# A change to a kernel

A Trainium2 kernel in Tile for eight cores. Each change is traced through the code before it is run; then its result is given, and at the end why.

## The inputs

From the reference program:

~~~python
kernel_name = 'mk_sandwich_d1_jaxref_r4_667b44'
~~~

The reference program's inputs, by name, type and shape, before any split over the cores:

~~~text
L0_attn_x: bfloat16 [2, 2048, 256]
L0_attn_Wq: bfloat16 [1024, 256]
L0_attn_Wk: bfloat16 [1024, 256]
L0_attn_Wv: bfloat16 [1024, 256]
L0_attn_Wa: bfloat16 [1024, 256]
L0_attn_ba: bfloat16 [1024]
L0_attn_Wb: bfloat16 [16, 256]
L0_attn_bb: bfloat16 [16]
L0_attn_Wg: bfloat16 [16, 256]
L0_attn_bg: bfloat16 [16]
L0_attn_WaR: bfloat16 [1024, 256]
L0_attn_baR: bfloat16 [1024]
L0_attn_Wo: bfloat16 [256, 1024]
L0_attn_ln_w: bfloat16 [256]
L0_attn_ln_b: bfloat16 [256]
L0_ffn_router_w: bfloat16 [64, 256]
L0_ffn_e_bias: bfloat16 [64]
L0_ffn_Wg: bfloat16 [64, 256, 128]
L0_ffn_Wu: bfloat16 [64, 256, 128]
L0_ffn_Wd: bfloat16 [64, 128, 256]
L0_ffn_SWg: bfloat16 [256, 256]
L0_ffn_SWu: bfloat16 [256, 256]
L0_ffn_SWd: bfloat16 [256, 256]
~~~

## The kernel

This version passes the check below. Parts that the changes do not touch are left out, as marked.

~~~python
import numpy as np
import ml_dtypes
import concourse.bass as bass
from concourse import mybir
from concourse.kernels.custom_comms.mesh import tile_mesh_alltoall_device, tile_mesh_allgather_device
AF = mybir.ActivationFunctionType
ALU = mybir.AluOpType
F32 = mybir.dt.float32
BF = mybir.dt.bfloat16
PSUM = bass.MemoryType.PSUM
DRAM = bass.MemoryType.DRAM
GROUPS = [list(range(8))]
C = 64
NB = 4
NC = 8
ORD = [(0, 0), (1, 1), (0, 1), (1, 0)]
def input_shard_spec():
    g = ("core_b", "hbm")
    return {
        "L0_attn_Wq": (g, None), "L0_attn_Wk": (g, None), "L0_attn_Wv": (g, None),
        "L0_attn_Wa": (g, None), "L0_attn_WaR": (g, None),
        "L0_attn_ba": (g,), "L0_attn_baR": (g,),
        "L0_attn_Wb": (g, None), "L0_attn_Wg": (g, None),
        "L0_attn_bb": (g,), "L0_attn_bg": (g,),
    }
def _consts():
# ... lines 27 to 29 left out
    cols["itile"] = np.tile((p[:, None] % 64 == np.arange(64)[None, :]).astype(float), (1, 8))
# ... lines 31 to 35 left out
    for l in range(6):
# ... lines 37 to 39 left out
        blk = ((s // (2 * m)) == (c // m)) & (((s // m) % 2) == 1)
        one = (np.where(s == tt, 1.0, 0.0) - blk)
        ym.append(np.tile(one, (1, 4)))
    cols["ymask"] = np.concatenate(ym, 1)
    same = (p[:, None] // 64) == (p[None, :] // 64)
    S, T = (p % 64)[:, None], (p % 64)[None, :]
# ... lines 46 to 48 left out
    for s_ in range(2):
# ... lines 50 to 62 left out
def kernel(tc, ins, outs):
    nc = tc.nc
    A = lambda n: (lambda t: t[tuple(slice(None) for _ in t.shape)])(ins["L0_attn_" + n])
# ... lines 66 to 72 left out
    V, S, G, T = nc.vector, nc.scalar, nc.gpsimd, nc.tensor
    NOSYNC = mybir.DependencyInfo(mybir.DependencyClass.NoSync, mybir.DependencyReason.DATA)
    EXPT = {"pl": None}
    def act(o, i, f, **kw):
        r = S.activation(o, i, f, **kw)
        if EXPT["pl"] is not None:
            tc.add_manual_dep(r.ins, EXPT["pl"].ins.name, NOSYNC, reason="table set")
        return r
    def mm(o, l, r, start=True, stop=True, **kw):
        T.matmul(o, l, r, start=start, stop=stop, **kw)
    from contextlib import ExitStack
    es = ExitStack()
    with es:
        cp = es.enter_context(tc.tile_pool(name="const", bufs=1))
        wp = es.enter_context(tc.tile_pool(name="ffnw", bufs=1))
        pp = es.enter_context(tc.tile_pool(name="persist", bufs=1))
        dp = es.enter_context(tc.tile_pool(name="dram", bufs=1, space=DRAM))
        cst = cp.tile([128, cnp.shape[1]], BF, name="cst")
        nc.sync.dma_start(out=cst[:], in_=c_dram[:, :])
        id32 = cp.tile([128, 128], F32, name="id32")
        nc.scalar.dma_start(out=id32[:], in_=i_dram[:, :])
        K = lambda n: cst[:, coff[n][0]:coff[n][1]]
        ident, itile, lm, lx, sel, xm0, onesbd, ones = [K(n) for n in ("ident", "itile", "lm", "lx", "sel", "xm0", "onesbd", "ones")]
        mask = K("mask")
        ymask = K("ymask")
        epsc = cp.tile([128, 1], F32, name="epsc")
        V.memset(epsc[:], 1e-5)
        S.preload_act_table_set("natural_log_exp_and_others")
        xo = pp.tile([128, NB, 256], BF, name="xo")
        x2 = pp.tile([128, NB, 256], F32, name="x2")
        hTb = pp.tile([128, 2, NB * 128], BF, name="hTb")
        coefT = pp.tile([64, NB * 128], BF, name="coefT")
        woT = pp.tile([128, 8, 256], BF, name="woT")
        rwT = pp.tile([128, 2, 64], F32, name="rwT")
        ebias = pp.tile([128, 64], BF, name="ebias")
        with ExitStack() as at:
            ap_ = at.enter_context(tc.tile_pool(name="attn", bufs=1))
            sp = at.enter_context(tc.tile_pool(name="small", bufs=3))
            psw = at.enter_context(tc.tile_pool(name="psw", bufs=4, space=PSUM))
            psi = at.enter_context(tc.tile_pool(name="psi", bufs=1, space=PSUM))
            psc = at.enter_context(tc.tile_pool(name="psc", bufs=1, space=PSUM))
            def wk(dt=F32):
                return psw.tile([128, 512 if dt == F32 else 1024], dt, name="wk", tag="wk")
            rawst = ExitStack()
            rp = rawst.enter_context(tc.tile_pool(name="raw", bufs=1))
            xin = rp.tile([128, 16, 256], BF, name="xin")
# ... lines 119 to 121 left out
            wraw = rp.tile([128, 5, 2, 256], BF, name="wraw")
            for i, n in enumerate(("Wa", "WaR", "Wq", "Wk", "Wv")):
                nc.scalar.dma_start(out=wraw[:, i, :, :], in_=A(n).rearrange("(o p) d -> p o d", p=128))
            bgraw = rp.tile([8, 256], BF, name="bgraw")
            nc.scalar.dma_start(out=bgraw[0:4, :], in_=A("Wb")[:, :])
            nc.scalar.dma_start(out=bgraw[4:8, :], in_=A("Wg")[:, :])
            brow = ap_.tile([1, 512], BF, name="brow")
            bgb = ap_.tile([8, 1], BF, name="bgb")
            nbg = ap_.tile([8, 1], F32, name="nbg")
# ... lines 131 to 135 left out
            lnwb = ap_.tile([128, 2, 2], BF, name="lnwb")
            nc.scalar.dma_start(out=lnwb[:, 0, :], in_=A("ln_w").rearrange("(k p) -> p k", p=128), )
            nc.scalar.dma_start(out=lnwb[:, 1, :], in_=A("ln_b").rearrange("(k p) -> p k", p=128))
            lnf = ap_.tile([128, 2, 2], F32, name="lnf")
            V.tensor_copy(out=lnf[:], in_=lnwb[:])
            for b in range(2):
                src = x[b, :, :].rearrange("(n r i) d -> r i n d", n=NB, r=8)
                nc.sync.dma_start(out=xo[b * 64:(b + 1) * 64, :, :], in_=src[bass.ds(pid, 1), :, :, :].rearrange("o i n d -> (o i) n d"))
            woraw = rp.tile([128, 2, 1024], BF, name="woraw")
            nc.scalar.dma_start(out=woraw[:], in_=A("Wo").rearrange("(o p) d -> p o d", p=128))
            rwraw = rp.tile([64, 256], BF, name="rwraw")
            nc.scalar.dma_start(out=rwraw[:], in_=Fi("router_w")[:, :])
            nc.scalar.dma_start(out=ebias[:], in_=Fi("e_bias").unsqueeze(0).to_broadcast([128, 64]))
            def load_group(pool, g, eng):
                w3 = pool.tile([128, 3, 8 if g < 8 else 2, 256], BF, name="w3_%d" % g)
                if g < 8:
                    sl = slice(g * 8, g * 8 + 8)
                    eng.dma_start(out=w3[:, 0].rearrange("p e (k i) -> p e k i", k=2), in_=Fi("Wg")[sl].rearrange("e (p k) i -> p e k i", k=2))
                    eng.dma_start(out=w3[:, 1].rearrange("p e (k i) -> p e k i", k=2), in_=Fi("Wu")[sl].rearrange("e (p k) i -> p e k i", k=2))
                    eng.dma_start(out=w3[:, 2], in_=Fi("Wd")[sl].rearrange("e i h -> i e h"))
                else:
                    for m_, n in ((0, "SWg"), (1, "SWu")):
                        for j in range(2):
                            eng.dma_start(out=w3[:, m_, j].rearrange("p (k i) -> p k i", k=2), in_=Fi(n).rearrange("(p k) i -> p k i", k=2)[:, :, j * 128:(j + 1) * 128])
                    eng.dma_start(out=w3[:, 2, 0:2], in_=Fi("SWd").rearrange("(j i) h -> i j h", j=2))
                return w3
            W3 = {}
            for g in (8, 0, 1):
                W3[g] = load_group(wp, g, nc.sync)
            wT = ap_.tile([128, 5, 2, 256], BF, name="wT")
            for i in range(5):
                pt = wk(BF)
                for k in range(2):
                    for o in range(2):
                        T.transpose(pt[:, k * 256 + o * 128:k * 256 + (o + 1) * 128], wraw[:, i, o, k * 128:(k + 1) * 128], ident)
                V.tensor_copy(out=wT[:, i, :, :].rearrange("p a b -> p (a b)"), in_=pt[:, 0:512])
            bgT = ap_.tile([128, 2, 8], BF, name="bgT")
            pt = wk(BF)
            for k in range(2):
                T.transpose(pt[:, k * 8:(k + 1) * 8], bgraw[:, k * 128:(k + 1) * 128], ident[0:8, 0:8])
            V.tensor_copy(out=bgT[:].rearrange("p a b -> p (a b)"), in_=pt[:, 0:16])
            xnT = ap_.tile([128, 2, 2048], BF, name="xnT")
            lall = ap_.tile([128, 16, 512], BF, name="lall")
            lbT = ap_.tile([8, 2048], BF, name="lbT")
            mv = ap_.tile([128, 16, 2], F32, name="mv")
            rs = ap_.tile([128, 16, 4], F32, name="rs")
            def rsqrt(dst, src):
                act(dst, src, AF.Ln, bias=epsc[:])
                return act(dst, dst, AF.Exp, scale=-0.5)
            for i in range(16):
                st = sp.tile([128, 6], F32, name="st")
# ... lines 187 to 193 left out
            def softplus(o, i, **kw):
                r = S.activation(o, i, AF.Softplus, scale=-1.0, **kw)
                tc.add_manual_dep(r.ins, last_exp.ins.name, NOSYNC, reason="table set")
                sps.append(r)
            V.tensor_tensor(rs[:, :, 3], rs[:, :, 2], rs[:, :, 0], ALU.mult)
            for q in range(4):
                xn4 = rp.tile([128, 4, 256], F32, name="xn4", bufs=2)
# ... lines 201 to 221 left out
            for r in sps:
                tc.add_manual_dep(EXPT["pl"].ins, r.ins.name, NOSYNC, reason="table set")
# ... lines 224 to 234 left out
            bp = at.enter_context(tc.tile_pool(name="blk", bufs=2))
            HS = lambda h: slice(h * 64, h * 64 + 64)
            blkd = [dict() for _ in range(NB)]
            NG = 2 * NB + 1
            grp = [dict() for _ in range(NG)]
            def gtile(g, nm, shape, dt, bufs=3):
                if nm not in grp[g]:
                    grp[g][nm] = bp.tile(shape, dt, name="g" + nm, bufs=bufs)
                return grp[g][nm]
            VR = lambda g: gtile(g, "VR", [128, 4, 2, 2, 64], F32, 4)
            ST = lambda g: gtile(g, "ST", [128, 4, 2, 2, 64], BF)
            UU = lambda g: gtile(g, "UU", [128, 4, 2, 2, 64], BF)
            FF = lambda g: gtile(g, "FF", [128, 4, 2, 2], F32, 5)
            def features(g):
                d = grp[g]
                ts0 = g * 256
                pn8 = lambda t: t.rearrange("p a (n t) -> p (a n) t", t=64)
                pm = psw.tile([128, 2, 2, 4], F32, name="wk", tag="wk")
# ... lines 253 to 257 left out
                em = bp.tile([128, 2, 2, 4], F32, name="em")
                act(em[:], pm[:], AF.Exp)
                Em = bp.tile([128, 8, 66], BF, name="Em", bufs=1)
                act(Em[:, :, 1:2], pm[:, :, 0, :].unsqueeze(3), AF.Exp, scale=-1.0)
                d["eend"] = bp.tile([128, 2, 2, 4], F32, name="eend")
                pk = psw.tile([128, 2, 256], F32, name="wk", tag="wk")
# ... lines 264 to 266 left out
                k2 = bp.tile([128, 512], BF, name="k2", bufs=1)
                act(k2[:], pk[:].rearrange("p a t -> p (a t)"), AF.Square)
                pn = wk()
                mm(pn[:], onesbd, k2[:])
                rn = bp.tile([128, 512], F32, name="rn", bufs=1)
                act(rn[:], pn[:], AF.Ln)
                act(rn[:], rn[:], AF.Exp, scale=-0.5)
                kn = bp.tile([128, 512], BF, name="kn", bufs=2)
                V.scalar_tensor_tensor(out=kn[:], in0=rn[:], scalar=1e12, in1=pk[:].rearrange("p a t -> p (a t)"), op0=ALU.min, op1=ALU.mult)
                kn3 = kn[:].rearrange("p (n t) -> p n t", t=64)
                Ep, ER = [], None
                for s_ in range(2):
                    pc = psw.tile([128, 2, 256], F32, name="wk", tag="wk")
                    for p in range(2):
                        for i in range(2):
                            lt = lall[:, 2 * g + i, s_ * 256 + p * 128:s_ * 256 + (p + 1) * 128]
                            mm(pc[:, p, i * 128:(i + 1) * 128], lt, lm, start=(p == 0 and i == 0), stop=False, skip_group_check=True)
                    if s_ == 0:
                        act(Em[:, :, 2:66], pn8(pc[:]), AF.Exp, scale=-1.0)
                    else:
                        ER = bp.tile([128, 512], BF, name="ER", bufs=1)
                        act(ER[:], pc[:].rearrange("p a t -> p (a t)"), AF.Exp, scale=-1.0)
                    act(d["eend"][:, :, s_, :], pc[:].rearrange("p a (n t) -> p a n t", t=64)[:, :, :, 63], AF.Exp, scale=-1.0)
                    for p in range(2):
                        mm(pc[:, p, :], sel[0:8, (s_ * 2 + p) * 128:(s_ * 2 + p + 1) * 128], lbT[:, ts0:ts0 + 256], start=False, stop=True, skip_group_check=True)
                    e = bp.tile([128, 512], BF, name="Ep%d" % s_, bufs=1)
                    act(e[:], pc[:].rearrange("p a t -> p (a t)"), AF.Exp)
                    Ep.append(e)
                FS = d["FS"] = bp.tile([128, 2, 4, 3, 64], BF, name="FS", bufs=4)
                FR = d["FR"] = bp.tile([128, 2, 4, 2, 64], BF, name="FR", bufs=4)
                fs = lambda j: FS[:, :, :, j, :].rearrange("p a n t -> p (a n) t")
                fr = lambda j: FR[:, :, :, j, :].rearrange("p a n t -> p (a n) t")
                ER3 = ER[:].rearrange("p (n t) -> p n t", t=64)
                for s_ in range(2):
                    ki = d["Ki%d" % s_] = bp.tile([128, 2, 256], BF, name="Ki%d" % s_, bufs=2)
                    (V if s_ == 0 else G).tensor_tensor(ki[:].rearrange("p a t -> p (a t)"), kn[:], Ep[s_][:], ALU.mult)
                V.tensor_tensor(fs(0), kn3, Em[:, :, 2:66], ALU.mult)
                V.tensor_tensor(fs(2), kn3, Em[:, :, 1:65], ALU.mult)
                V.tensor_tensor(fr(0), kn3, ER3, ALU.mult)
                pq = psw.tile([128, 2, 256], F32, name="wk", tag="wk")
                for p in range(2):
                    for k in range(2):
                        mm(pq[:, p, :], wT[:, 2, k, p * 128:(p + 1) * 128], xnT[:, k, ts0:ts0 + 256], start=(k == 0), stop=(k == 1))
                V.tensor_tensor(fs(1), pn8(pq[:]), Em[:, :, 2:66], ALU.mult)
                V.tensor_tensor(fr(1), pn8(pq[:]), ER3, ALU.mult)
                f = bp.tile([128, 2, 2, 4], F32, name="f")
                if g == 0:
                    G.tensor_copy(out=f[:, :, :, 0:1], in_=em[:, :, :, 0:1])
                else:
                    G.tensor_tensor(f[:, :, :, 0:1], grp[g - 1]["eend"][:, :, :, 3:4], em[:, :, :, 0:1], ALU.mult)
                G.tensor_tensor(f[:, :, :, 1:4], d["eend"][:, :, :, 0:3], em[:, :, :, 1:4], ALU.mult)
                for s_ in range(2):
                    G.tensor_copy(out=FF(g + s_)[:, :, :, s_], in_=f[:, :, s_, :].rearrange("p a n -> p n a"))
                pts = [psw.tile([128, 2, 4, 64], F32, name="wk", tag="wk") for _ in range(2)]
                for p in range(2):
                    for n in range(4):
                        for s_, h in ORD:
                            mm(pts[s_][HS(h), p, n, :], d["Ki%d" % s_][HS(h), p, n * 64:(n + 1) * 64], ident[HS(h), HS(h)])
                for s_ in range(2):
                    kt = d["KT%d" % s_] = bp.tile([128, 2, 4, 64], BF, name="KT%d" % s_, bufs=4)
                    S.copy(out=kt[:], in_=pts[s_][:])
                pv = psw.tile([128, 4, 2, 64], F32, name="wk", tag="wk")
                for n in range(4):
                    tok = slice(ts0 + n * 64, ts0 + n * 64 + 64)
                    for k in range(2):
                        for h in range(2):
                            rv = wT[:, 4, k, :].rearrange("p (a h i) -> p a h i", a=2, h=2)[:, :, h, :]
                            mm(pv[h * 64:(h + 1) * 64, n, :, :], xnT[:, k, tok], rv, start=(k == 0), stop=(k == 1))
                S.copy(out=VR(g)[:, :, :, 0, :], in_=pv[:])
            def intra(g):
                d = grp[g]
                for p in range(2):
                    d["MS%d" % p] = bp.tile([128, 4, 3, 64], BF, name="MS%d" % p, bufs=3)
                    d["MR%d" % p] = bp.tile([128, 4, 2, 64], BF, name="MR%d" % p, bufs=3)
                for n0 in range(0, 4, 2):
                    pa = [psw.tile([128, 2, 3, 64], F32, name="wk", tag="wk") for _ in range(2)]
                    for n in (n0, n0 + 1):
                        for p, h in ORD:
                            mm(pa[p][HS(h), n - n0, :, :], d["Ki0"][HS(h), p, n * 64:(n + 1) * 64], d["FS"][HS(h), p, n, :, :])
                    for p in range(2):
                        V.tensor_tensor(d["MS%d" % p][:, n0:n0 + 2].rearrange("p n a t -> p n (a t)"), pa[p][:].rearrange("p n a t -> p n (a t)"),
                                        mask.unsqueeze(1).to_broadcast([128, 2, 192]), ALU.mult)
                        bd_ = d["MS%d" % p][:, n0:n0 + 2, 0, :]
                        G.tensor_tensor(bd_, bd_, itile[:, 0:128].rearrange("p (n t) -> p n t", n=2), ALU.add)
                pa = [psw.tile([128, 4, 2, 64], F32, name="wk", tag="wk") for _ in range(2)]
                for n in range(4):
                    for p, h in ORD:
                        mm(pa[p][HS(h), n, :, :], d["Ki1"][HS(h), p, n * 64:(n + 1) * 64], d["FR"][HS(h), p, n, :, :])
                for p in range(2):
                    V.tensor_tensor(d["MR%d" % p][:].rearrange("p n a t -> p n (a t)"), pa[p][:].rearrange("p n a t -> p n (a t)"),
                                    mask[:, 0:128].unsqueeze(1).to_broadcast([128, 4, 128]), ALU.mult)
                    bd_ = d["MR%d" % p][:, :, 0, :]
                    G.tensor_tensor(bd_, bd_, itile[:, 0:256].rearrange("p (n t) -> p n t", n=4), ALU.add)
            yes = {}
            for par in range(2):
                for l in range(1, 6):
                    t_ = ap_.tile([128, 2, 4, 64], BF, name="ye%d%d" % (l, par))
                    G.tensor_copy(out=t_[:].rearrange("p a n t -> p (a n t)"), in_=itile)
                    yes[(l, par)] = t_
            def half_of(v, l, w):
                return v.rearrange("p (q two m) -> p q two m", two=2, m=1 << l)[:, :, w, :]
            ivt = psi.tile([128, 2, 512], F32, name="iv")
            def inverse(g, s_):
                e = grp[g]
                M = [e[("MS%d" if s_ == 0 else "MR%d") % p] for p in range(2)]
                iv = ivt[:, :, s_ * 256:(s_ + 1) * 256]
                ivv = iv.rearrange("p a (k n c) -> p a k n c", k=2, n=4)
                tx = e["TX%d" % s_] = bp.tile([128, 2, 2, 4, 64], BF, name="TX%d" % s_, bufs=3)
                G.tensor_copy(out=tx[:, :, 0].rearrange("p a n t -> p a (n t)"), in_=itile.rearrange("p (a t) -> p a t", a=2))
                for p in range(2):
                    V.tensor_tensor(tx[:, p, 1], M[p][:, :, 0, :], xm0.unsqueeze(1).to_broadcast([128, 4, 64]), ALU.mult)
                for l in range(6):
                    m = 1 << l
                    ye = yes.get((l, (2 * g + s_) % 2))
                    for n in range(4):
                        for p, h in ORD:
                            r = itile[HS(h), 0:64] if l == 0 else tx[HS(h), p, 0, n, :]
                            mm(ivv[HS(h), p, 0, n, :], M[p][HS(h), n, 0, :], half_of(r, l, 0))
                    dst = tx[:, :, 0] if l == 0 else ye[:]
                    yo = dst.rearrange("p a n (q two m) -> p a (n q) two m", two=2, m=m)[:, :, :, 0, :]
                    V.tensor_tensor(yo, iv[:, :, 0:128].rearrange("p a (q m) -> p a q m", m=m),
                                    ymask[:, l * 128:(l + 1) * 128].rearrange("p (q m) -> p q m", m=m).unsqueeze(1).to_broadcast([128, 2, 128 // m, m]), ALU.mult)
                    if l == 0:
                        continue
                    for n in range(4):
                        for p, h in ORD:
                            if l < 5:
                                mm(ivv[HS(h), p, 0, n, :], tx[HS(h), p, 1, n, :], half_of(ye[HS(h), p, n, :], l, 0))
                            mm(ivv[HS(h), p, 1, n, :], ye[HS(h), p, n, :], half_of(tx[HS(h), p, 1, n, :], l, 1))
                    for p in range(2):
                        if l < 5:
                            v = tx[:, p]
                            dst = bass.AP(v.tensor, v.offset, [v.ap[0], [256 + m, 2], [2 * m, 128 // m], [1, m]])
                            S.copy(out=dst, in_=iv[:, p, 0:256].rearrange("p (k q m) -> p k q m", k=2, m=m))
                        else:
                            S.copy(out=tx[:, p, 1].rearrange("p n (two m) -> p n two m", two=2)[:, :, 1, :], in_=iv[:, p, 128:256].rearrange("p (n m) -> p n m", n=4))
            ch = psc.tile([128, 2, 512], F32, name="ch")
            chv = lambda i: ch[:, :, i * 128:(i + 1) * 128].rearrange("p a (s t) -> p a s t", s=2)
            def chain(g):
                sysl = [s_ for s_ in range(2) if 0 <= g - s_ < 2 * NB]
                ss = slice(sysl[0], sysl[-1] + 1)
                ns = len(sysl)
                gd = {s_: grp[g - s_] for s_ in sysl}
                FX = ("FS", "FR")
                st, uu, vr, ff = ST(g), UU(g), VR(g), FF(g)
                for n in range(4):
                    for s_ in sysl:
                        if g == s_ and n == 0:
                            G.memset(st[:, 0, :, s_, :], 0.0)
                    sc_ = [s_ for s_ in sysl if not (g == s_ and n == 0)]
                    if sc_:
                        s2 = slice(sc_[0], sc_[-1] + 1)
                        V.tensor_tensor(st[:, n, :, s2, :], chv(2)[:, :, s2, :], ff[:, n, :, s2].unsqueeze(3).to_broadcast([128, 2, len(sc_), 64]), ALU.mult)
                    for s_ in sysl:
                        for p, h in ORD:
                            mm(ch[HS(h), p, s_ * 64:(s_ + 1) * 64], gd[s_][FX[s_]][HS(h), p, n, 0, :], st[HS(h), n, p, s_, :])
                    rhs = sp.tile([128, 2, 2, 64], BF, name="rhs", bufs=2)
                    V.tensor_tensor(rhs[:, :, ss, :], vr[:, n, :, ss, :], chv(0)[:, :, ss, :], ALU.subtract)
                    for s_ in sysl:
                        for p, h in ORD:
                            mm(ch[HS(h), p, 128 + s_ * 64:128 + (s_ + 1) * 64], gd[s_]["TX%d" % s_][HS(h), p, 1, n, :], rhs[HS(h), p, s_, :])
                    V.tensor_copy(out=uu[:, n, :, ss, :], in_=chv(1)[:, :, ss, :])
                    for s_ in sysl:
                        for p, h in ORD:
                            o_ = ch[HS(h), p, 256 + s_ * 64:256 + (s_ + 1) * 64]
                            mm(o_, ident[HS(h), HS(h)], st[HS(h), n, p, s_, :], start=True, stop=False)
                            mm(o_, gd[s_]["KT%d" % s_][HS(h), p, n, :], uu[HS(h), n, p, s_, :], start=False, stop=True)
                    if n % 2 == 0:
                        continue
                    n0 = n - 1
                    if g < 2 * NB:
                        for nn in (n0, n):
                            for p, h in ORD:
                                o_ = ch[HS(h), p, 384 + (nn - n0) * 64:384 + (nn - n0 + 1) * 64]
                                mm(o_, gd[0]["FS"][HS(h), p, nn, 2, :], st[HS(h), nn, p, 0, :], start=True, stop=False)
                                mm(o_, gd[0]["MS%d" % p][HS(h), nn, 2, :], uu[HS(h), nn, p, 0, :], start=False, stop=True)
                        r1 = sp.tile([128, 2, 2, 64], F32, name="r1", bufs=2)
                        V.tensor_tensor(r1[:], vr[:, n0:n0 + 2, :, 0, :], chv(3).rearrange("p a n t -> p n a t"), ALU.subtract)
                        G.tensor_scalar(out=VR(g + 1)[:, n0:n0 + 2, :, 1, :], in0=r1[:], scalar1=1.0, scalar2=-1.0, op0=ALU.min, op1=ALU.max)
                    if g >= 1:
                        pg_ = grp[g - 1]
                        for nn in (n0, n):
                            for p, h in ORD:
                                o_ = ch[HS(h), p, 384 + (nn - n0) * 64:384 + (nn - n0 + 1) * 64]
                                mm(o_, ST(g - 1)[HS(h), nn, p, 0, :], pg_["FS"][HS(h), p, nn, 1, :], start=True, stop=False)
                                mm(o_, UU(g - 1)[HS(h), nn, p, 0, :], pg_["MS%d" % p][HS(h), nn, 1, :], start=False, stop=False)
                                mm(o_, st[HS(h), nn, p, 1, :], pg_["FR"][HS(h), p, nn, 1, :], start=False, stop=False)
                                mm(o_, uu[HS(h), nn, p, 1, :], pg_["MR%d" % p][HS(h), nn, 1, :], start=False, stop=True)
                        bk, q1 = blkd[(g - 1) // 2], ((g - 1) % 2) * 4 + n0
                        if "send" not in bk:
                            bk["send"] = bp.tile([128, 8, 128], BF, name="send")
                        S.copy(out=bk["send"][:, q1:q1 + 2, :].rearrange("p n (a t) -> p n a t", a=2), in_=chv(3).rearrange("p a n t -> p n a t"))
            def layernorm(dst, src, add=None):
                st = sp.tile([128, 6], F32, name="st")
                m_ = sp.tile([128, 2], F32, name="m_")
                r_ = sp.tile([128, 1], F32, name="r_")
                V.bn_stats(out=st[:], in_=src)
                V.bn_aggr(out=m_[:], in_=st[:])
                rsqrt(r_[:], m_[:, 1:2])
                V.tensor_scalar(out=dst, in0=src, scalar1=m_[:, 0:1], scalar2=r_[:], op0=ALU.subtract, op1=ALU.mult)
            def post(b):
                d = blkd[b]
                rv = d["recv"]
                po = wk()
                for kt in range(8):
                    g, p = kt // 2, kt % 2
                    for bb in range(2):
                        mm(po[bb * 64:(bb + 1) * 64, 0:256], rv[:, 4 * bb + g, p * 64:(p + 1) * 64], woT[:, kt, :], start=(kt == 0), stop=(kt == 7))
                y = sp.tile([128, 256], F32, name="y", bufs=1)
                layernorm(y[:], xo[:, b, :])
                att = sp.tile([128, 256], F32, name="att", bufs=1)
                V.tensor_tensor(att[:], po[:, 0:256], y[:], ALU.add)
                z = att
                layernorm(z[:], att[:])
                V.tensor_tensor(x2[:, b, :], z[:], xo[:, b, :], ALU.add)
                hh = sp.tile([128, 256], F32, name="hh", bufs=1)
# ... lines 483 to 486 left out
                hT = sp.tile([128, 2, 128], F32, name="hT", bufs=1)
# ... lines 488 to 492 left out
                sc = sp.tile([128, 64], F32, name="sc", bufs=1)
# ... lines 494 to 496 left out
                sfc = sp.tile([128, 64], F32, name="sfc", bufs=1)
                V.tensor_tensor(sfc[:], sc[:], ebias[:], ALU.add)
                g8 = sp.tile([128, 8, 8], F32, name="g8", bufs=1)
                for g in range(8):
                    V.max(out=g8[:, g, :], in_=sfc[:, g * 8:(g + 1) * 8])
                gs = sp.tile([128, 8], F32, name="gs")
                V.tensor_tensor(gs[:], g8[:, :, 0], g8[:, :, 1], ALU.add)
                gm = sp.tile([128, 8], F32, name="gm")
                V.max(out=gm[:], in_=gs[:])
                V.memset(gm[:, 4:8], 3.0e38)
                gr = sp.tile([128, 8], F32, name="gr")
                V.match_replace(out=gr[:], in_to_replace=gm[:], in_values=gs[:], imm_value=-3.0e38)
                V.tensor_scalar(out=gr[:], in0=gr[:], scalar1=-2.9e38, scalar2=None, op0=ALU.is_lt)
                msk = sp.tile([128, 64], F32, name="msk", bufs=1)
                V.tensor_tensor(msk[:].rearrange("p (g e) -> p g e", g=8), sfc[:].rearrange("p (g e) -> p g e", g=8),
                                gr[:].unsqueeze(2).to_broadcast([128, 8, 8]), ALU.mult)
                t8 = sp.tile([128, 8], F32, name="t8")
                V.max(out=t8[:], in_=msk[:])
                mr = sp.tile([128, 64], F32, name="mr", bufs=1)
                V.match_replace(out=mr[:], in_to_replace=t8[:], in_values=msk[:], imm_value=-3.0e38)
                w = sp.tile([128, 64], F32, name="w", bufs=1)
                ws = sp.tile([128, 1], F32, name="ws")
                V.scalar_tensor_tensor(out=w[:], in0=mr[:], scalar=-2.9e38, in1=sc[:], op0=ALU.is_lt, op1=ALU.mult, accum_out=ws[:])
                V.tensor_scalar(out=ws[:], in0=ws[:], scalar1=1e-20, scalar2=None, op0=ALU.add)
                V.reciprocal(ws[:], ws[:])
                cf = sp.tile([128, 64], F32, name="cf", bufs=1)
                V.tensor_scalar(out=cf[:], in0=w[:], scalar1=ws[:], scalar2=2.5, op0=ALU.mult, op1=ALU.mult)
                pc = wk()
                T.transpose(pc[0:64, 0:128], cf[:], id32[:])
                V.tensor_copy(out=coefT[:, b * 128:(b + 1) * 128], in_=pc[0:64, 0:128])
            def exchange(b):
                d = blkd[b]
                d["recv"] = bp.tile([128, 8, 128], BF, name="recv", bufs=1)
                tile_mesh_alltoall_device(tc, d["recv"][:], d["send"][:], replica_groups=GROUPS)
            def prep(g):
                features(g)
                intra(g)
                inverse(g, 0)
                inverse(g, 1)
            prep(0)
            prep(1)
            for g in range(NG):
                if g + 2 < 2 * NB:
                    prep(g + 2)
                with tc.high_priority():
                    chain(g)
                if g >= 2 and g % 2 == 0:
                    exchange(g // 2 - 1)
                if g >= 3 and g % 2 == 1:
                    post((g - 3) // 2)
            post(NB - 1)
        with ExitStack() as ft:
            wq = ft.enter_context(tc.tile_pool(name="ffnw2", bufs=1))
            fp = ft.enter_context(tc.tile_pool(name="ffn", bufs=3))
            psg = ft.enter_context(tc.tile_pool(name="psg", bufs=2, space=PSUM))
            psa = ft.enter_context(tc.tile_pool(name="psa", bufs=1, space=PSUM))
            cdram = dp.tile([64, 512], BF, name="cdram")
            nc.sync.dma_start(out=cdram[:], in_=coefT[:])
            acc = [psa.tile([128, 512], F32, name="acc%d" % t) for t in range(4)]
            cb = None
            for g in (2, 3, 4, 5, 6, 7):
                W3[g] = load_group(wq, g, nc.scalar)
            order = [64, 65] + list(range(64))
            for idx, e in enumerate(order):
                if e < 64 and e % 8 == 0:
                    cb = fp.tile([128, 8, 512], BF, name="cb", bufs=2)
                    nc.sync.dma_start(out=cb[:], in_=cdram[e:e + 8, :].unsqueeze(0).to_broadcast([128, 8, 512]))
                pg = psg.tile([128, 512], F32, name="pg")
                pu = psg.tile([128, 512], F32, name="pu")
# ... lines 566 to 569 left out
                sg = fp.tile([128, 512], BF, name="sg")
                S.activation(sg[:], pg[:], AF.Silu)
                if e < 64:
                    sg2 = fp.tile([128, 512], BF, name="sg2")
                    (G if idx % 3 == 0 else V).tensor_tensor(sg2[:], sg[:], cb[:, e % 8, :], ALU.mult)
                else:
                    sg2 = sg
                hm = fp.tile([128, 512], BF, name="hm")
                V.tensor_tensor(hm[:], pu[:], sg2[:], ALU.mult)
                for t in range(4):
                    mm(acc[t][:, 0:256], hm[:, t * 128:(t + 1) * 128], W3[e // 8][:, 2, e % 8, :], start=(idx == 0), stop=(idx == 65))
            res = fp.tile([128, NB, 256], BF, name="res", bufs=1)
            for t in range(4):
                st = fp.tile([128, 6], F32, name="fst")
                m_ = fp.tile([128, 2], F32, name="fm")
                r_ = fp.tile([128, 1], F32, name="fr")
                z = fp.tile([128, 256], F32, name="fz")
# ... lines 587 to 592 left out
            every = fp.tile([128, 8, 1024], BF, name="every", bufs=1)
# ... lines 594 to 599 left out
~~~

## The check

Each version is built for the chip and then run in the instruction-level simulator with its race detector on. The run must end, and the outputs must be finite and agree with the reference within bounds. A version can fail by a data race, a semaphore race, a deadlock, NaN or inf, wrong values, a read of memory that it has not written, or a refusal by the build. The simulator fills memory that was never written with NaN and refuses most reads of bytes that still belong to an earlier tile. Tile gives a tile its slot at its first write; tiles of one tag take their slots in the order in which the code first writes them, while other ready work may be reordered; a deadlock over slots is found when the kernel is built. The race detector takes semaphore waits and drains, with what follows from them, as order. Queue order serves between TensorE's matmuls and transposes, except in the row-tile case below; on another engine it does not order a compute instruction's write after an earlier compute instruction's read, whatever the distance. It also counts as data races, when nothing orders them, two engines on one PSUM bank and 32-partition quadrant, reads included; two matmuls from different row tiles of one tiling mode into one bank and quadrant; and two Pool instructions in which different Q7 cores both read or both write the same 16 partitions, the cores being counted from each operand's start partition. A wait on an engine's compute instruction covers its earlier compute instructions. Most reads of SBUF or PSUM bytes last written under another tensor's name are refused, padding included.

## Change 1, to the kernel above

~~~diff
--- before.py
+++ after.py
@@ -255,6 +255,7 @@
                         for i in range(2):
                             lt = lall[:, 2 * g + i, s_ * 256 + p * 128:s_ * 256 + (p + 1) * 128]
                             mm(pm[:, p, s_, 2 * i:2 * i + 2], lt, lx)
+                yield
                 em = bp.tile([128, 2, 2, 4], F32, name="em")
                 act(em[:], pm[:], AF.Exp)
                 Em = bp.tile([128, 8, 66], BF, name="Em", bufs=1)
@@ -268,6 +269,7 @@
                 act(k2[:], pk[:].rearrange("p a t -> p (a t)"), AF.Square)
                 pn = wk()
                 mm(pn[:], onesbd, k2[:])
+                yield
                 rn = bp.tile([128, 512], F32, name="rn", bufs=1)
                 act(rn[:], pn[:], AF.Ln)
                 act(rn[:], rn[:], AF.Exp, scale=-0.5)
@@ -276,6 +278,7 @@
                 kn3 = kn[:].rearrange("p (n t) -> p n t", t=64)
                 Ep, ER = [], None
                 for s_ in range(2):
+                    yield
                     pc = psw.tile([128, 2, 256], F32, name="wk", tag="wk")
                     for p in range(2):
                         for i in range(2):
@@ -303,6 +306,7 @@
                 V.tensor_tensor(fs(0), kn3, Em[:, :, 2:66], ALU.mult)
                 V.tensor_tensor(fs(2), kn3, Em[:, :, 1:65], ALU.mult)
                 V.tensor_tensor(fr(0), kn3, ER3, ALU.mult)
+                yield
                 pq = psw.tile([128, 2, 256], F32, name="wk", tag="wk")
                 for p in range(2):
                     for k in range(2):
@@ -317,6 +321,7 @@
                 G.tensor_tensor(f[:, :, :, 1:4], d["eend"][:, :, :, 0:3], em[:, :, :, 1:4], ALU.mult)
                 for s_ in range(2):
                     G.tensor_copy(out=FF(g + s_)[:, :, :, s_], in_=f[:, :, s_, :].rearrange("p a n -> p n a"))
+                yield
                 pts = [psw.tile([128, 2, 4, 64], F32, name="wk", tag="wk") for _ in range(2)]
                 for p in range(2):
                     for n in range(4):
@@ -325,6 +330,7 @@
                 for s_ in range(2):
                     kt = d["KT%d" % s_] = bp.tile([128, 2, 4, 64], BF, name="KT%d" % s_, bufs=4)
                     S.copy(out=kt[:], in_=pts[s_][:])
+                yield
                 pv = psw.tile([128, 4, 2, 64], F32, name="wk", tag="wk")
                 for n in range(4):
                     tok = slice(ts0 + n * 64, ts0 + n * 64 + 64)
@@ -336,9 +342,10 @@
             def intra(g):
                 d = grp[g]
                 for p in range(2):
-                    d["MS%d" % p] = bp.tile([128, 4, 3, 64], BF, name="MS%d" % p, bufs=3)
-                    d["MR%d" % p] = bp.tile([128, 4, 2, 64], BF, name="MR%d" % p, bufs=3)
+                    d["MS%d" % p] = bp.tile([128, 4, 3, 64], BF, name="MS%d" % p, bufs=4)
+                    d["MR%d" % p] = bp.tile([128, 4, 2, 64], BF, name="MR%d" % p, bufs=4)
                 for n0 in range(0, 4, 2):
+                    yield
                     pa = [psw.tile([128, 2, 3, 64], F32, name="wk", tag="wk") for _ in range(2)]
                     for n in (n0, n0 + 1):
                         for p, h in ORD:
@@ -348,6 +355,7 @@
                                         mask.unsqueeze(1).to_broadcast([128, 2, 192]), ALU.mult)
                         bd_ = d["MS%d" % p][:, n0:n0 + 2, 0, :]
                         G.tensor_tensor(bd_, bd_, itile[:, 0:128].rearrange("p (n t) -> p n t", n=2), ALU.add)
+                yield
                 pa = [psw.tile([128, 4, 2, 64], F32, name="wk", tag="wk") for _ in range(2)]
                 for n in range(4):
                     for p, h in ORD:
@@ -365,41 +373,48 @@
                     yes[(l, par)] = t_
             def half_of(v, l, w):
                 return v.rearrange("p (q two m) -> p q two m", two=2, m=1 << l)[:, :, w, :]
-            ivt = psi.tile([128, 2, 512], F32, name="iv")
-            def inverse(g, s_):
+            def inverse(g):
                 e = grp[g]
-                M = [e[("MS%d" if s_ == 0 else "MR%d") % p] for p in range(2)]
-                iv = ivt[:, :, s_ * 256:(s_ + 1) * 256]
-                ivv = iv.rearrange("p a (k n c) -> p a k n c", k=2, n=4)
-                tx = e["TX%d" % s_] = bp.tile([128, 2, 2, 4, 64], BF, name="TX%d" % s_, bufs=3)
-                G.tensor_copy(out=tx[:, :, 0].rearrange("p a n t -> p a (n t)"), in_=itile.rearrange("p (a t) -> p a t", a=2))
-                for p in range(2):
-                    V.tensor_tensor(tx[:, p, 1], M[p][:, :, 0, :], xm0.unsqueeze(1).to_broadcast([128, 4, 64]), ALU.mult)
+                M = [[e[("MS%d", "MR%d")[s_] % p] for p in range(2)] for s_ in range(2)]
+                tx = [bp.tile([128, 2, 2, 4, 64], BF, name="TX%d" % s_, bufs=3) for s_ in range(2)]
+                iv = [psi.tile([128, 2, 2, 4, 32], F32, name="iv%d" % s_) for s_ in range(2)]
+                for s_ in range(2):
+                    e["TX%d" % s_] = tx[s_]
+                    G.tensor_copy(out=tx[s_][:, :, 0].rearrange("p a n t -> p a (n t)"), in_=itile.rearrange("p (a t) -> p a t", a=2))
+                    for p in range(2):
+                        V.tensor_tensor(tx[s_][:, p, 1], M[s_][p][:, :, 0, :], xm0.unsqueeze(1).to_broadcast([128, 4, 64]), ALU.mult)
                 for l in range(6):
                     m = 1 << l
-                    ye = yes.get((l, (2 * g + s_) % 2))
-                    for n in range(4):
-                        for p, h in ORD:
-                            r = itile[HS(h), 0:64] if l == 0 else tx[HS(h), p, 0, n, :]
-                            mm(ivv[HS(h), p, 0, n, :], M[p][HS(h), n, 0, :], half_of(r, l, 0))
-                    dst = tx[:, :, 0] if l == 0 else ye[:]
-                    yo = dst.rearrange("p a n (q two m) -> p a (n q) two m", two=2, m=m)[:, :, :, 0, :]
-                    V.tensor_tensor(yo, iv[:, :, 0:128].rearrange("p a (q m) -> p a q m", m=m),
-                                    ymask[:, l * 128:(l + 1) * 128].rearrange("p (q m) -> p q m", m=m).unsqueeze(1).to_broadcast([128, 2, 128 // m, m]), ALU.mult)
+                    ye = [yes.get((l, s_)) for s_ in range(2)]
+                    for p in range(2):
+                        for n in range(4):
+                            for s_, h in ORD:
+                                r = itile[HS(h), 0:64] if l == 0 else tx[s_][HS(h), p, 0, n, :]
+                                mm(iv[s_][HS(h), p, 0, n, :], M[s_][p][HS(h), n, 0, :], half_of(r, l, 0))
+                    for s_ in range(2):
+                        dst = tx[s_][:, :, 0] if l == 0 else ye[s_][:]
+                        yo = dst.rearrange("p a n (q two m) -> p a (n q) two m", two=2, m=m)[:, :, :, 0, :]
+                        V.tensor_tensor(yo, iv[s_][:, :, 0].rearrange("p a n (q m) -> p a (n q) m", m=m),
+                                        ymask[:, l * 128:(l + 1) * 128].rearrange("p (q m) -> p q m", m=m).unsqueeze(1).to_broadcast([128, 2, 128 // m, m]), ALU.mult)
+                    yield
                     if l == 0:
                         continue
-                    for n in range(4):
-                        for p, h in ORD:
+                    for p in range(2):
+                        for n in range(4):
+                            for s_, h in ORD:
+                                if l < 5:
+                                    mm(iv[s_][HS(h), p, 0, n, :], tx[s_][HS(h), p, 1, n, :], half_of(ye[s_][HS(h), p, n, :], l, 0))
+                            for s_, h in ORD:
+                                mm(iv[s_][HS(h), p, 1, n, :], ye[s_][HS(h), p, n, :], half_of(tx[s_][HS(h), p, 1, n, :], l, 1))
+                    for s_ in range(2):
+                        for p in range(2):
                             if l < 5:
-                                mm(ivv[HS(h), p, 0, n, :], tx[HS(h), p, 1, n, :], half_of(ye[HS(h), p, n, :], l, 0))
-                            mm(ivv[HS(h), p, 1, n, :], ye[HS(h), p, n, :], half_of(tx[HS(h), p, 1, n, :], l, 1))
-                    for p in range(2):
-                        if l < 5:
-                            v = tx[:, p]
-                            dst = bass.AP(v.tensor, v.offset, [v.ap[0], [256 + m, 2], [2 * m, 128 // m], [1, m]])
-                            S.copy(out=dst, in_=iv[:, p, 0:256].rearrange("p (k q m) -> p k q m", k=2, m=m))
-                        else:
-                            S.copy(out=tx[:, p, 1].rearrange("p n (two m) -> p n two m", two=2)[:, :, 1, :], in_=iv[:, p, 128:256].rearrange("p (n m) -> p n m", n=4))
+                                v = tx[s_][:, p]
+                                dst = bass.AP(v.tensor, v.offset, [v.ap[0], [256 + m, 2], [2 * m, 128 // m], [1, m]])
+                                S.copy(out=dst, in_=iv[s_][:, p].rearrange("p k n (q m) -> p k (n q) m", m=m))
+                        if l == 5:
+                            S.copy(out=tx[s_][:, :, 1].rearrange("p a n (two m) -> p a n two m", two=2)[:, :, :, 1, :], in_=iv[s_][:, :, 1])
+                    yield
             ch = psc.tile([128, 2, 512], F32, name="ch")
             chv = lambda i: ch[:, :, i * 128:(i + 1) * 128].rearrange("p a (s t) -> p a s t", s=2)
             def chain(g):
@@ -431,31 +446,40 @@
                             o_ = ch[HS(h), p, 256 + s_ * 64:256 + (s_ + 1) * 64]
                             mm(o_, ident[HS(h), HS(h)], st[HS(h), n, p, s_, :], start=True, stop=False)
                             mm(o_, gd[s_]["KT%d" % s_][HS(h), p, n, :], uu[HS(h), n, p, s_, :], start=False, stop=True)
+                    yield
                     if n % 2 == 0:
                         continue
                     n0 = n - 1
                     if g < 2 * NB:
+                        pr = [psw.tile([128, 2, 64], F32, name="wk", tag="wk") for _ in range(2)]
                         for nn in (n0, n):
                             for p, h in ORD:
-                                o_ = ch[HS(h), p, 384 + (nn - n0) * 64:384 + (nn - n0 + 1) * 64]
-                                mm(o_, gd[0]["FS"][HS(h), p, nn, 2, :], st[HS(h), nn, p, 0, :], start=True, stop=False)
-                                mm(o_, gd[0]["MS%d" % p][HS(h), nn, 2, :], uu[HS(h), nn, p, 0, :], start=False, stop=True)
+                                mm(pr[p][HS(h), nn - n0, :], gd[0]["FS"][HS(h), p, nn, 2, :], st[HS(h), nn, p, 0, :], start=True, stop=False)
+                            for p, h in ORD:
+                                mm(pr[p][HS(h), nn - n0, :], gd[0]["MS%d" % p][HS(h), nn, 2, :], uu[HS(h), nn, p, 0, :], start=False, stop=True)
                         r1 = sp.tile([128, 2, 2, 64], F32, name="r1", bufs=2)
-                        V.tensor_tensor(r1[:], vr[:, n0:n0 + 2, :, 0, :], chv(3).rearrange("p a n t -> p n a t"), ALU.subtract)
+                        for p in range(2):
+                            V.tensor_tensor(r1[:, :, p, :], vr[:, n0:n0 + 2, p, 0, :], pr[p][:], ALU.subtract)
                         G.tensor_scalar(out=VR(g + 1)[:, n0:n0 + 2, :, 1, :], in0=r1[:], scalar1=1.0, scalar2=-1.0, op0=ALU.min, op1=ALU.max)
-                    if g >= 1:
-                        pg_ = grp[g - 1]
-                        for nn in (n0, n):
-                            for p, h in ORD:
-                                o_ = ch[HS(h), p, 384 + (nn - n0) * 64:384 + (nn - n0 + 1) * 64]
-                                mm(o_, ST(g - 1)[HS(h), nn, p, 0, :], pg_["FS"][HS(h), p, nn, 1, :], start=True, stop=False)
-                                mm(o_, UU(g - 1)[HS(h), nn, p, 0, :], pg_["MS%d" % p][HS(h), nn, 1, :], start=False, stop=False)
-                                mm(o_, st[HS(h), nn, p, 1, :], pg_["FR"][HS(h), p, nn, 1, :], start=False, stop=False)
-                                mm(o_, uu[HS(h), nn, p, 1, :], pg_["MR%d" % p][HS(h), nn, 1, :], start=False, stop=True)
-                        bk, q1 = blkd[(g - 1) // 2], ((g - 1) % 2) * 4 + n0
-                        if "send" not in bk:
-                            bk["send"] = bp.tile([128, 8, 128], BF, name="send")
-                        S.copy(out=bk["send"][:, q1:q1 + 2, :].rearrange("p n (a t) -> p n a t", a=2), in_=chv(3).rearrange("p a n t -> p n a t"))
+                        yield
+                if g >= 1:
+                    pg_ = grp[g - 1]
+                    po = [psw.tile([128, 4, 64], F32, name="wk", tag="wk") for _ in range(2)]
+                    for nn in range(4):
+                        for p, h in ORD:
+                            mm(po[p][HS(h), nn, :], ST(g - 1)[HS(h), nn, p, 0, :], pg_["FS"][HS(h), p, nn, 1, :], start=True, stop=False)
+                        for p, h in ORD:
+                            mm(po[p][HS(h), nn, :], UU(g - 1)[HS(h), nn, p, 0, :], pg_["MS%d" % p][HS(h), nn, 1, :], start=False, stop=False)
+                        for p, h in ORD:
+                            mm(po[p][HS(h), nn, :], st[HS(h), nn, p, 1, :], pg_["FR"][HS(h), p, nn, 1, :], start=False, stop=False)
+                        for p, h in ORD:
+                            mm(po[p][HS(h), nn, :], uu[HS(h), nn, p, 1, :], pg_["MR%d" % p][HS(h), nn, 1, :], start=False, stop=True)
+                    bk, q1 = blkd[(g - 1) // 2], ((g - 1) % 2) * 4
+                    if "send" not in bk:
+                        bk["send"] = bp.tile([128, 8, 128], BF, name="send")
+                    for p in range(2):
+                        S.copy(out=bk["send"][:, q1:q1 + 4, p * 64:(p + 1) * 64], in_=po[p][:])
+                    yield
             def layernorm(dst, src, add=None):
                 st = sp.tile([128, 6], F32, name="st")
                 m_ = sp.tile([128, 2], F32, name="m_")
@@ -529,17 +553,31 @@
                 d["recv"] = bp.tile([128, 8, 128], BF, name="recv", bufs=1)
                 tile_mesh_alltoall_device(tc, d["recv"][:], d["send"][:], replica_groups=GROUPS)
             def prep(g):
-                features(g)
-                intra(g)
-                inverse(g, 0)
-                inverse(g, 1)
-            prep(0)
-            prep(1)
+                yield from features(g)
+                yield from intra(g)
+                yield from inverse(g)
+            def run(gen):
+                for _ in gen:
+                    pass
+            def merge(a, b):
+                for _ in a:
+                    next(b, None)
+                    next(b, None)
+                    next(b, None)
+                run(b)
+            def chain_hi(g):
+                it = chain(g)
+                while True:
+                    with tc.high_priority():
+                        try:
+                            next(it)
+                        except StopIteration:
+                            return
+                    yield
+            run(prep(0))
+            run(prep(1))
             for g in range(NG):
-                if g + 2 < 2 * NB:
-                    prep(g + 2)
-                with tc.high_priority():
-                    chain(g)
+                merge(chain_hi(g), prep(g + 2) if g + 2 < 2 * NB else iter(()))
                 if g >= 2 and g % 2 == 0:
                     exchange(g // 2 - 1)
                 if g >= 3 and g % 2 == 1:
~~~

### Trace

1. Hunks, in order.
- `features`: seven yields (two by the `s_` loop run twice); "wk" tiles live across some of them.
- `intra`: three yields; MS0, MS1, MR0, MR1 go from 3 to 4 slots.
- `inverse`: both systems in one generator; `ivt` (2 banks) becomes `iv0`, `iv1`.
- `chain`: yields; columns 384–511 of `ch` replaced by "wk" tiles `pr` and `po`; `send` filled four chunks at a time.
- Driver: `merge`, `chain_hi`, `run`.

2. PSUM space. psw has 4 one-bank slots. `iv0` holds 2·2·4·32 = 512 fp32, which is 2 KiB, one bank; `iv1` the same. `ch` has 1024 fp32, two banks. 4 + 2 + 2 = 8, the bank count. Do the two iv names share one slot? `acc%d` with bufs=1 keeps four accumulators live by name, so names make the tags. Fits.

3. The generator order for g = 1. Chain yields: n=0 once, n=1 twice, n=2 once, n=3 twice, after `po` once: 7. Prep yields: 7 + 3 + 1 + 5·2 = 21. After each chain yield `merge` takes three prep segments, so segments 1–3 follow n=0, 4–6 the scan of n=1, 7–9 its `pr`, 10–12 n=2, 13–15 the scan of n=3, 16–18 its `pr`, 19–21 `po`; `run(b)` ends the rest. For g=0 there are 6 chain yields and `run(b)` takes more. For g ≥ 6, `next(b, None)` on `iter(())` is harmless. `chain_hi` leaves `high_priority` before it yields.

4. Can "wk" order close a cycle? The first-write order for g=1 is pm, pk, pn, pc, pc, pq, pr, pr, pts, pts, pv, pa ×2, pa ×2, pa ×2, pr, pr, po, po. Segment 2 reads pm and leaves pk and pn pending; segment 3 finishes both; each later prep tile is consumed inside its own segment. `pr` needs only chain(1) and data of groups already prepared, never prep(3). At most two unread tiles stand before a pair, so nothing waits on its successor here.

5. Does a prep tile consumer wait for a slot that `po` must free? `po` of chain(g) reads `pg_["MS%d" % p]` and `pg_["MR%d" % p]`, group g−1. prep(g+2) writes MS in segment 9, before `po` in the code. Live groups are g−1, g, g+1, g+2: four. With three slots the `pa` readers would wait for `po` while holding the banks `po` needs; `bufs=4` closes that.

6. Other tags under the same test.
- FS, FR, KT have 4, for g−1 to g+2.
- FF has 5: FF(g+3) takes the slot of FF(g−2), finished in chain(g−2).
- VR has 4: VR(g+2) takes VR(g−2).
- ST and UU have 3; chain(g) reads only g and g−1.
- TX has 3: TX0(g+2) takes TX0(g−1), read in chain(g−1). TX1(g+2) takes TX1(g−1), last read by chain(g) at n=3. That tile's first write is in segment 11, ahead of n=3 in code; it holds no "wk" tile, since `inverse` uses only psi, and the n=3 scan does not need prep(g+2). `other ready work` can proceed, so no cycle.

7. Inverse values. `yes[(l, par)]` was keyed by (2g+s_)%2, which is s_; `yes.get((l, s_))` is the same tile. For l=0 the output goes to `tx[s_][:, :, 0]`. At l=1, m=2: iv viewed as `p a (n q) m` gives 64 blocks of 2 per p, matching the mask and `dst`. The copy's AP steps [258,2],[4,64],[1,2] name first halves and 256+2 onwards for second halves, the old addresses. At l=5 the single copy reads `iv[s_][:, :, 1]`, shape [128,2,4,32], into the upper 32 columns. Three free dims suffice. Values agree.

8. One bank now holds both p. Does a start flag damage a pending sum? Every iv matmul starts and stops alone, so only finished data lose their bits; the Trainium skill's PSUM page says that `first_mm` clears bits, not data. Closed.

9. `pr` and `po` groups. For each nn four starts go to (p,h): two banks by two 64-partition halves, each distinct. The continuing matmuls finish them before the next nn starts. Per bank and quadrant only one group is open, in the sense of the PSUM page's zero region. `post` already opens both halves of one bank without `skip_group_check`. Row tile h always writes partitions `HS(h)`, so two row tiles never meet in one quadrant.

10. Readers. `r1[:, :, p, :]` is [128,2,64], as are `vr[:, n0:n0+2, p, 0, :]` and `pr[p][:]`; only one PSUM input. G reads r1 and writes VR, both SBUF. `send[:, q1:q1+4, p*64:(p+1)*64]` matches `po[p]` [128,4,64]; q1 is 0 or 4, and both fill eight chunks before `exchange`. Chain(8) has `sysl=[1]`, skips `pr`, and `st[..., 1, :]`, `uu[..., 1, :]` are written. All tiles keep their tracked dependencies.

11. SBUF growth: MS 1536·2 plus MR 1024·2 = 5120 bytes per partition. In bytes, small tiles at 32: blk 110304, attn 45600, small 9728, ffnw 27648, persist 13952, const about 5668 if `ones` and `ident` are 128 wide and lines left out add nothing. Sum about 212900, against the SBUF page's approximate 208 KiB, 212992. The raw pool must be closed by then, in omitted lines (before the growth it would already overflow otherwise). The widths in `_consts` and any tile in the omitted parts of `features` or `post` decide the last bytes; the printed lines show a fit, barely.

12. Forecast. Order, slots, accumulation and shapes all close. The riskiest new access is `po` reading MS and MR of g−1 after prep(g+2) has written its own, closed by `bufs=4`. The remaining doubt is a refusal for SBUF space, which printed lines do not establish. A pass is expected.

Verdict before the run: it passes the check (chance of passing: 66 in 100).

### Result

The version was refused by the build.

~~~text
ValueError: Not enough space for pool "blk" with 107.71875 kb per partition, max_allocated=0 in MemoryType.SB. There was 107.625 kb per partition left
Pool allocated at kernel.py:264
~~~

## Trying a fix

The message concerns the SBUF pool "blk": it asks 107.71875 kb per partition, 110304 bytes, and 107.625 kb, 110208 bytes, is left. It is 96 bytes too large. `MS0` and `MS1` take 4·3·64·2 = 1536 bytes per slot, `MR0` and `MR1` 4·2·64·2 = 1024, so raising the four tags to `bufs=4` in `intra` added 5120 bytes where 5024 were spare. The fourth slots are kept: `prep(g + 2)` writes its masks before `po` of `chain(g)` reads group g−1. A repair can free 96 bytes elsewhere in "blk". `kn` holds 1024 bytes in each of two slots, yet its printed readers all lie in the same call of `features`; like `k2`, `rn`, `ER` and `Ep%d`, it can live in one. That single line more than covers the shortage.

~~~diff
--- before.py
+++ after.py
@@ -274,5 +274,5 @@
                 act(rn[:], pn[:], AF.Ln)
                 act(rn[:], rn[:], AF.Exp, scale=-0.5)
-                kn = bp.tile([128, 512], BF, name="kn", bufs=2)
+                kn = bp.tile([128, 512], BF, name="kn", bufs=1)
                 V.scalar_tensor_tensor(out=kn[:], in0=rn[:], scalar=1e12, in1=pk[:].rearrange("p a t -> p (a t)"), op0=ALU.min, op1=ALU.mult)
                 kn3 = kn[:].rearrange("p (n t) -> p n t", t=64)
~~~

"blk" falls to 109280 bytes, 928 below what is left. The new wait is of the write of `kn` for group g+2 on the readers for g+1, which `V` and `G` run. They come earlier in the code and need only `Ki0`, `Ki1`, `FS` and `FR` slots freed by earlier work, so no cycle closes while `pk` is held. What remains is a fault of the interleaving that the refusal hid, or space taken later in left-out parts. Chance of passing: 82 in 100.

The patched version passed the check.

The pass confirms that 1024 bytes less in "blk" suffice and that nothing later in the build or run objects. The patch cures the fault for the check and keeps every part of the change; it was not run on a chip. It gives up the second slot of `kn`, so one group's write waits for the previous group's readers. Those readers use `Ep`, `Em` and `ER` too, beside the slots that the forecast names. `em` and `f`, 64 bytes a slot, both cut to one, look like another place, untested.

## Why change 1 failed

The deciding rule, that a pool's whole need per partition must fit in the space left, comes from the message. Each tag in a pool takes its slot size times `bufs`, so a slot added to four tags is paid four times. Before the change three slots per mask tag kept "blk" under the limit. The PSUM edits and the yields take no SBUF.

On a chip. The build refuses this version, so no program exists and nothing reaches a chip.

The trace in hindsight. Step 11 went wrong. Its "blk" figure equals the message's exactly. It then added the pools to "about 212900" and set that against "the SBUF page's approximate 208 KiB, 212992", reading a margin of some 92 bytes as "a fit, barely". The page's figure is approximate, and the const figure was itself "about". The estimates of the other pools and of the limit were together off by roughly 190 bytes; the message does not say which of the two.

A sum that near the limit made a refusal at least as likely as a fit, yet the last step leaned to a pass. Step 5's account of why four slots serve the new order is not contradicted: the patched version keeps them and passes. That pass also bears out the forecast's view that order, PSUM slots, accumulation and shapes close, though it tests no step alone.

To carry over. When a change raises `bufs` in a nearly full SBUF pool, add the new slots in bytes and treat a total within a few hundred bytes of an approximate limit as a likely refusal. Then look in the same pool for a tile whose readers all finish inside one call and whose second slot can be spared.
